# A change to a kernel

A Trainium2 kernel in raw Bass. Each change is traced through the code before it is run; then its result is given, and at the end why.

## The inputs

The reference program's inputs, by name, type and shape:

~~~text
x: float32 [8, 128, 256]
fside_S2_0: float32 [128]
ctx_2048: float32 [8, 128, 256]
L0_attn_Wq: float32 [256, 256]
L0_attn_bq: float32 [256]
L0_attn_Bq: float32 [16, 256]
L0_attn_Aq: float32 [256, 16]
L0_attn_Wk: float32 [256, 256]
L0_attn_bk: float32 [256]
L0_attn_Bk: float32 [16, 256]
L0_attn_Ak: float32 [256, 16]
L0_attn_Wv: float32 [256, 256]
L0_attn_bv: float32 [256]
L0_attn_Bv: float32 [16, 256]
L0_attn_Av: float32 [256, 16]
L0_attn_Wo: float32 [256, 256]
L0_attn_bo: float32 [256]
L0_attn_Bo: float32 [16, 256]
L0_attn_Ao: float32 [256, 16]
L0_xattn_k: float32 [16, 256]
L0_ffn_wg: float32 [256, 8]
L0_ffn_w1: float32 [8, 128, 256]
L0_ffn_w2: float32 [8, 256, 128]
~~~

## The kernel

This version passes the check below. Parts that the changes do not touch are left out, as marked.

~~~python
from contextlib import ExitStack
import concourse.bass as bass
from concourse import mybir
F32 = mybir.dt.float32
F32R = mybir.dt.float32r
I32 = mybir.dt.int32
ALU = mybir.AluOpType
ACT = mybir.ActivationFunctionType
AX = mybir.AxisListType
B = 8
S = 128
D = 256
C = D // 128
HEADS, HD = 16, 16
GROUPS = 4
GH = HEADS // GROUPS
RANK = 16
LORA = 8.0 / RANK
SCALE = HD ** -0.5
NH = 16
CH = S // NH
E, TOP, HID = 8, 4, 128
EPS = 1e-5
NEWTON = 3
NEWTON_OPS = 1 + 4 * NEWTON
MATS = 4
Q, K, V, O = range(MATS)
HALVES = 2
HB = B // HALVES
CONV_BUFS = 4
TOEP_SLOTS = CONV_BUFS
EXPERT_BUFS = 4
HID_BUFS = 4
WARM = 13
AHEAD = 2
FFN_W = C * E * HID + E * D
W_PARTS = 8
W_PART = FFN_W // W_PARTS
IDENT, BLOCK, HMASK, TRI, CONSTS = 0, 128, 256, 264, 328
def program(nc, x, xT, ctx_rows, ctx_cols, WT, loraB, loraA, bqk, bvo, skip_bias, toep, ffnT, wgT, consts, out):
    with ExitStack() as stack:
        def sb(name, shape, dt=F32):
            return stack.enter_context(nc.sbuf_tensor(name, shape, dt))
        def sem(name):
            return stack.enter_context(nc.semaphore(name))
# ... lines 46 to 65 left out
        earlier = const_sb[:, TRI:TRI + E * E]
# ... lines 67 to 81 left out
        x2 = x_sb
# ... lines 83 to 97 left out
        x2T = kM[:, 0].rearrange("p c e w s -> p c (e w s)")
        x2T_hi = sb("x2T_hi", [128, C, B * S], F32R)
        x2T_lo = sb("x2T_lo", [128, C, B * S], F32R)
        gateT = sb("gateT", [E, B * S])
        gate = sb("gate", [S, B, E])
        above = sb("above", [S, B, E * E])
        ties = sb("ties", [S, B, E * E])
        rank = sb("rank", [S, B, E])
        chosen = sb("chosen", [S, B, E])
        top = sb("top", [S, B])
        soft = sb("soft", [S, B, E])
        total = sb("total", [S, B])
        weight = sb("weight", [S, B, E])
# ... lines 111 to 114 left out
        bank = [stack.enter_context(nc.psum_tensor(f"bank{i}", [128, 512], F32)) for i in range(8)]
# ... lines 116 to 120 left out
        ps_gates_T, ps_gates = (ps_hidden[1], ps_turn[0]), (ps_expert[3], ps_turn[1])
# ... lines 122 to 141 left out
        kv_ready, conv_done, z_ready, mixT_ready = sem("kv_ready"), sem("conv_done"), sem("z_ready"), sem("mixT_ready")
        mix_done, x2_summed, x2_ready = sem("mix_done"), sem("x2_summed"), sem("x2_ready")
        x2T_done, x2T_ready, gateT_done, gateT_ready, gate_done, gating, gate_exp = (
            sem("x2T_done"), sem("x2T_ready"), sem("gateT_done"), sem("gateT_ready"), sem("gate_done"),
            sem("gating"), sem("gate_exp"))
# ... lines 147 to 149 left out
        final_ready = sem("final_ready")
        def half(n):
            return slice(HB * n, HB * n + HB)
        def w1(t, c, e):
            return t[:, c * E * HID + e * HID:c * E * HID + (e + 1) * HID]
        def w2(t, e):
            return t[:, C * E * HID + e * D:C * E * HID + (e + 1) * D]
        block = stack.enter_context(nc.Block())
        @block.sync
        def _(sp):
            sp.dma_start(loraB_sb, loraB).then_inc(ld_lora, 16)
            sp.dma_start(loraA_sb, loraA).then_inc(ld_lora, 16)
            sp.dma_start(w_sb[:, Q:V], WT[:, Q:V]).then_inc(ld_w[0], 16)
            sp.dma_start(xT_sb[:, 0], xT[0]).then_inc(ld_xT[0], 16)
            sp.dma_start(w_sb[:, V:], WT[:, V:]).then_inc(ld_w[1], 16)
            sp.dma_start(xT_sb[:, 1], xT[1]).then_inc(ld_xT[1], 16)
            sp.dma_start(x_sb[:], x.rearrange("b s d -> s b d")).then_inc(ld_x, 16)
            sp.dma_start(ctx_r[:], ctx_rows.rearrange("b s d -> s b d")).then_inc(ld_ctx, 16)
            sp.dma_start(ctx_c[:], ctx_cols).then_inc(ld_ctx, 16)
            for u in range(TOEP_SLOTS):
                sp.dma_start(toep_sb[:, u], toep[u]).then_inc(ld_toep[u], 16)
            sp.dma_start(wg_sb[:], wgT).then_inc(ld_wg, 16)
            sp.dma_start(ffn_sb[:], ffnT[:, 0:FFN_W // 2]).then_inc(ld_ffn, 16)
            with sp.Fori(2, B - 1, 2) as i:
                for slot in range(2):
                    sp.wait_ge(v_done, i + slot - 1)
                    sp.dma_start(xT_sb[:, slot], xT[bass.ds(i + slot, 1)].rearrange("o p c s -> (o p) c s")
                                 ).then_inc(ld_xT[slot], 16)
            sp.wait_ge(w_lo_ready, W_PARTS // 2)
            sp.dma_start(ffn_sb[:], ffnT[:, FFN_W // 2:]).then_inc(ld_ffn, 16)
            for n in range(HALVES):
                with sp.Fori(TOEP_SLOTS if n == 0 else 0, NH - TOEP_SLOTS + 1, TOEP_SLOTS) as i:
                    for u in range(TOEP_SLOTS):
                        sp.wait_ge(conv_done, NH * n + i + u - TOEP_SLOTS + 1)
                        sp.dma_start(toep_sb[:, u], toep[bass.ds(i + u, 1)].rearrange("o p k m -> (o p) k m")
                                     ).then_inc(ld_toep[u], 16)
            with sp.Fori(0, B) as b:
                sp.wait_ge(final_ready, b + 1)
                sp.dma_start(out[bass.ds(b, 1)].rearrange("o s d -> (o s) d"),
                             final[:, bass.ds(b, 1), :].rearrange("s o d -> s (o d)")).then_inc(stored, 16)
            sp.wait_ge(stored, 16 * B)
        @block.scalar
        def _(act):
            act.dma_start(const_sb[:], consts).then_inc(ld_const, 16)
            act.dma_start(bqk_sb[:], bqk).then_inc(ld_small, 16)
            act.dma_start(bvo_sb[:], bvo.partition_broadcast(128)).then_inc(ld_small, 16)
            act.dma_start(skip_sb[:], skip_bias).then_inc(ld_small, 16)
            def qk_out(b, slot):
                act.wait_ge(qk_done, b + 1)
                for c in range(C):
                    for m, buf in ((Q, qT), (K, kT)):
                        nc.scalar.activation(buf[:, slot, c], ps_qk[:, (2 * c + m) * S:(2 * c + m + 1) * S],
                                             ACT.Identity, bias=bqk_sb[:, m, c:c + 1]).then_inc(qk_ready, 1)
            def exp(G, par, first=False):
                act.wait_ge(shifted_ready, G + 1)
                if not first:
                    act.wait_ge(turned_done, G - 1)
                nc.scalar.activation(probs[:, par], shifted[:, par], ACT.Exp, scale=SCALE).then_inc(probs_ready, 1)
            def turned_out(G, par, first=False):
                act.wait_ge(turned_done, G + 1)
                if not first:
                    act.wait_ge(pv_done, G - 1)
                nc.scalar.copy(probsT[:, par], ps_turned[par][:]).then_inc(probsT_ready, 1)
            def vT_out(b):
                act.wait_ge(vT_done, b + 1)
                nc.scalar.copy(vT[:, bass.ds(b, 1)].rearrange("p o c s -> p (o c s)"), ps_v[:, D:2 * D]
                               ).then_inc(vT_ready, 1)
            def weights_hi(part, second):
                nc.scalar.copy(ffn_hi[:, bass.ds(W_PART * part, W_PART)],
                               ffn_sb[:, bass.ds(W_PART * (part - W_PARTS // 2 * second), W_PART)]).then_inc(w_hi_ready, 1)
            def step(b, slot, before=2, last=False, part=None):
                for g in range(GROUPS):
                    G = GROUPS * b + g
                    exp(G, g % 2, before == 0 and g < 2)
                    if g == 0 and not last:
                        if before:
                            act.wait_ge(scores_done, GROUPS * b)
                            act.wait_ge(kM_ready, 4 * b)
                        qk_out(b + 1, 1 - slot)
                    if g == GROUPS - 1 and before == 2:
                        vT_out(b - 2)
                    turned_out(G, g % 2, before == 0 and g < 2)
                    if g == 2 and part is not None:
                        weights_hi(part, 0)
            act.wait_ge(warm_ready, 1)
            nc.scalar.activation(warmed[:], warm[:, 0:1], ACT.Exp)
            act.wait_ge(ld_small, 48)
            qk_out(0, 0)
            step(0, 0, before=0)
            act.wait_ge(ld_ctx, 32)
            nc.scalar.activation(skip_ctx[:].rearrange("p b d -> p (b d)"), ctx_r[:].rearrange("p b d -> p (b d)"),
                                 ACT.Copy, scale=skip_sb[:, 0:1]).then_inc(skip_ready, 1)
            step(1, 1, before=1)
            act.wait_ge(ld_ffn, 16)
            with act.Fori(2, B - 3, 2) as i:
                step(i, 0, part=i - 2)
                step(i + 1, 1, part=i - 1)
            step(B - 2, 0)
            step(B - 1, 1, last=True)
            vT_out(B - 2)
            act.wait_ge(ld_ffn, 32)
            weights_hi(W_PARTS // 2, 1)
            vT_out(B - 1)
            for part in range(W_PARTS // 2 + 1, W_PARTS):
                weights_hi(part, 1)
            def x2_norm(n):
                act.wait_ge(offset_ready if n == 0 else offset_here, 1)
                for q in range(HB):
                    nc.scalar.activation(x2[:, HB * n + q], x2[:, HB * n + q], ACT.Identity, bias=offset[:, q:q + 1],
                                         scale=rstd[:, q:q + 1]).then_inc(x2_ready, 1)
            def x2T_out(n):
                for q in range(2):
                    pair = 2 * n + q
                    act.wait_ge(x2T_done, pair + 1)
                    for t in (x2T, x2T_hi):
                        nc.scalar.copy(t[:].rearrange("p c (b s) -> p c b s", b=B)[:, :, 2 * pair:2 * pair + 2, :],
                                       ps_turn[q][:].rearrange("p (b c s) -> p c b s", b=2, c=C)).then_inc(x2T_ready, 1)
            def gateT_out(n):
                act.wait_ge(gateT_done, n + 1)
                nc.scalar.copy(gateT[:, n * 512:(n + 1) * 512], ps_gates_T[n][0:E, :]).then_inc(gateT_ready, 1)
            def gate_exponent(n):
                act.wait_ge(gating, GATING_OPS * n + GATE_SHIFTED)
                nc.scalar.activation(soft[:, half(n)], soft[:, half(n)], ACT.Exp).then_inc(gate_exp, 1)
            def relu(k, e, first=False):
                act.wait_ge(h_done, k + 1)
                if not first:
                    act.wait_ge(h_split, k - HID_BUFS + 1)
                    act.wait_ge(expert_done, k - HID_BUFS + 1)
                for t in (hT, hT_hi):
                    nc.scalar.activation(t[:, e % HID_BUFS], ps_hidden[e % 2][:, 0:2 * S], ACT.Relu).then_inc(h_ready, 1)
            x2_norm(0)
            x2T_out(0)
            gateT_out(0)
            for e in range(E):
                relu(e, e, e < HID_BUFS)
                if e == 1:
                    gate_exponent(0)
            x2_norm(1)
            x2T_out(1)
            gateT_out(1)
            for e in range(AHEAD):
                relu(E + e, e)
            gate_exponent(1)
            with act.Fori(1, B // 2 - 1) as p:
                for e in range(AHEAD, E + AHEAD):
                    relu(E * p + e, e % E)
            for e in range(AHEAD, E):
                relu(E * (B // 2 - 1) + e, e)
        @block.gpsimd
        def _(pool):
            nc.gpsimd.memset(ones[:], 0.0).then_inc(cleared, 1)
            nc.gpsimd.memset(vz[:], 0.0).then_inc(cleared, 1)
            nc.gpsimd.memset(minus_half[:], -0.5).then_inc(cleared, 1)
            nc.gpsimd.memset(three_halves[:], 1.5).then_inc(cleared, 1)
            nc.gpsimd.memset(minus_one[:], -1.0).then_inc(cleared, 1)
            pool.wait_ge(cleared, 1)
            nc.gpsimd.memset(ones[:, 0, 0:HD], 1.0).then_inc(cleared, 1)
            nc.gpsimd.memset(ones[:, 1, HD:2 * HD], 1.0).then_inc(cleared, 1)
            def mask_keys(b, slot):
                for c in range(C):
                    pool.wait_ge(qk_ready, 4 * b + 2 * c + 2)
                    for e in range(2):
                        nc.gpsimd.tensor_tensor(
                            kM[:, slot, c, e], kT[:, slot, c].unsqueeze(1).to_broadcast([128, GH, S]),
                            head_mask[:, e].unsqueeze(2).to_broadcast([128, GH, S]), ALU.mult).then_inc(kM_ready, 1)
            def inverse_root(call, n, steps=range(NEWTON)):
                done = NEWTON_OPS * call
                v, hv, a, y = nw_v[:, 0:n], nw_h[:, 0:n], nw_a[:, 0:n], rstd[:, 0:n]
                if 0 in steps:
                    pool.wait_ge(guessed, call + 1)
                    nc.gpsimd.tensor_tensor(hv, v, minus_half[:, 0:n], ALU.mult).then_inc(newton, 1)
                for k in steps:
                    at = done + 1 + 4 * k
                    pool.wait_ge(newton, at)
                    nc.gpsimd.tensor_tensor(a, y, y, ALU.mult).then_inc(newton, 1)
                    pool.wait_ge(newton, at + 1)
                    nc.gpsimd.tensor_tensor(a, a, hv, ALU.mult).then_inc(newton, 1)
                    pool.wait_ge(newton, at + 2)
                    nc.gpsimd.tensor_tensor(a, a, three_halves[:, 0:n], ALU.add).then_inc(newton, 1)
                    pool.wait_ge(newton, at + 3)
                    nc.gpsimd.tensor_tensor(y, y, a, ALU.mult).then_inc(newton, 1)
            def row_offset(call):
                pool.wait_ge(newton, NEWTON_OPS * (call + 1))
                nc.gpsimd.tensor_tensor(offset[:], moments[:, :, 0], rstd[:], ALU.mult).then_inc(offset_mult, 1)
                pool.wait_ge(offset_mult, 1)
                nc.gpsimd.tensor_tensor(offset[:], offset[:], minus_one[:], ALU.mult).then_inc(offset_ready, 1)
            def base(b, slot):
                pool.wait_ge(direct_ready, b + 1)
                row = x1[:, bass.ds(b, 1), :].rearrange("p o d -> p (o d)")
                nc.gpsimd.tensor_tensor(row, x1_now[:, slot], direct[:, bass.ds(b, 1), :].rearrange("p o d -> p (o d)"),
                                        ALU.add).then_inc(base_ready, 1)
            def products(n, h, slot, first=False):
                k = NH * n + h
                if not first:
                    pool.wait_ge(conv_done, k - CONV_BUFS + 1)
                shape = [128, HB * C, CH, CH]
                at = lambda t: t[:, half(n), :, bass.ds(CH * h, CH)].rearrange("p b c i -> p (b c) i")
                nc.gpsimd.tensor_tensor(
                    kv[:, slot].rearrange("p (m i j) -> p m i j", i=CH, j=CH), at(vT).unsqueeze(3).to_broadcast(shape),
                    at(ctx_c).unsqueeze(2).to_broadcast(shape), ALU.mult).then_inc(kv_ready, 1)
            pool.wait_ge(ld_const, 16)
            mask_keys(0, 0)
            mask_keys(1, 1)
            def with_bias(b):
                one = x_sb[:, bass.ds(b, 1), :].rearrange("p o d -> p (o d)")
                nc.gpsimd.tensor_tensor(one, one, bvo_sb[:, 1], ALU.add).then_inc(xb_ready, 1)
            def gate_direct(b, slot):
                pool.wait_ge(x1_ready, b + 1)
                nc.gpsimd.tensor_tensor(gated[:, bass.ds(b, 1), :].rearrange("p o d -> p (o d)"), x1_now[:, slot],
                                        skip_ctx[:, bass.ds(b, 1), :].rearrange("p o d -> p (o d)"), ALU.mult
                                        ).then_inc(gated_ready, 1)
            def weights_lo(part, second):
                pool.wait_ge(w_hi_ready, part + 1)
                cut = bass.ds(W_PART * part, W_PART)
                whole = ffn_sb[:, bass.ds(W_PART * (part - W_PARTS // 2 * second), W_PART)]
                nc.gpsimd.tensor_tensor(ffn_lo[:, cut], whole, ffn_hi[:, cut].bitcast(F32), ALU.subtract
                                        ).then_inc(w_lo_ready, 1)
            pool.wait_ge(ld_x, 16)
            pool.wait_ge(ld_small, 48)
            with_bias(0)
            pool.wait_ge(cleared, 7)
            def step(b, slot, before=2, last=False, part=None):
                if not last:
                    pool.wait_ge(scores_done, GROUPS * b)
                    mask_keys(b + 1, 1 - slot)
                with_bias(b)
                if before == 2:
                    gate_direct(b - 2, slot)
                inverse_root(b - 1, 1)
                if part is not None:
                    weights_lo(part, 0)
                if before == 2:
                    base(b - 2, slot)
            step(1, 1, before=1)
            pool.wait_ge(skip_ready, 1)
            with pool.Fori(2, B - 3, 2) as i:
                step(i, 0, part=i - 2)
                step(i + 1, 1, part=i - 1)
            step(B - 2, 0)
            pool.wait_ge(ld_ctx, 32)
            pool.wait_ge(vT_ready, HB)
            products(0, 0, 0, True)
            products(0, 1, 1, True)
# ... lines 393 to 397 left out
            products(0, 5, 1)
            inverse_root(B - 1, 1, (0,))
            products(0, 6, 2)
            inverse_root(B - 1, 1, range(1, NEWTON))
            base(B - 2, 0)
            products(0, 7, 3)
            gate_direct(B - 1, 1)
            with pool.Fori(8, NH - 3, CONV_BUFS) as i:
                for u in range(CONV_BUFS):
                    products(0, i + u, u)
            base(B - 1, 1)
            pool.wait_ge(vT_ready, B)
            with pool.Fori(0, NH // CONV_BUFS - 1) as i:
                for u in range(CONV_BUFS):
                    products(1, CONV_BUFS * i + u, u)
                weights_lo(i + W_PARTS // 2, 1)
            inverse_root(B, HB)
            row_offset(B)
            for u in range(CONV_BUFS):
                products(1, NH - CONV_BUFS + u, u)
            weights_lo(W_PARTS - 1, 1)
            def split_x2T(pair):
                pool.wait_ge(x2T_ready, 2 * pair + 2)
                at = lambda t: t[:, :, 2 * S * pair:2 * S * (pair + 1)]
                nc.gpsimd.tensor_tensor(at(x2T_lo), at(x2T), at(x2T_hi).bitcast(F32), ALU.subtract).then_inc(x2T_split, 1)
            def split_hidden(k, e, first=False):
                pool.wait_ge(h_ready, 2 * k + 2)
                if not first:
                    pool.wait_ge(expert_done, k - HID_BUFS + 1)
                u = e % HID_BUFS
                nc.gpsimd.tensor_tensor(hT_lo[:, u], hT[:, u], hT_hi[:, u].bitcast(F32), ALU.subtract).then_inc(h_split, 1)
            split_x2T(0)
            split_x2T(1)
            for e in range(E):
                split_hidden(e, e, e < HID_BUFS)
            split_x2T(2)
            split_x2T(3)
            with pool.Fori(1, B // 2) as p:
                for e in range(E):
                    split_hidden(E * p + e, e)
                    if 3 <= e < 3 + NEWTON:
                        inverse_root(B + p, 2, (e - 3,))
        @block.vector
        def _(dve):
            def row(t, b):
                return t[:, bass.ds(b, 1), :].rearrange("p o d -> p (o d)")
            def statistics(rows, here=False):
                n = len(rows)
                dve.drain()
                for u, r in enumerate(rows):
                    nc.vector.bn_stats(stats[:, u], r)
                dve.drain()
                for u in range(n):
                    nc.vector.bn_aggr(moments[:, u], stats[:, u])
                dve.drain()
                v, y = nw_v[:, 0:n], rstd[:, 0:n]
                nc.vector.tensor_scalar(v, moments[:, 0:n, 1], EPS, None, ALU.add)
                dve.drain()
                first_guess = nc.vector.tensor_scalar(y.bitcast(I32), v.bitcast(I32), -0.5, float(0x5F3759DF), ALU.mult,
                                                      ALU.add)
                if here:
                    root_here(n)
                else:
                    first_guess.then_inc(guessed, 1)
            rooting = [0]
            def root_here(n):
                def link(ins):
                    rooting[0] += 1
                    ins.then_inc(rooted, 1)
                    dve.wait_ge(rooted, rooting[0])
                hv, a, y = nw_h[:, 0:n], nw_a[:, 0:n], rstd[:, 0:n]
                nc.vector.tensor_scalar(hv, moments[:, 0:n, 1], EPS, -0.5, ALU.add, ALU.mult)
                dve.drain()
                for _ in range(NEWTON):
                    link(nc.vector.tensor_tensor(a, y, y, ALU.mult))
                    link(nc.vector.tensor_tensor(a, a, hv, ALU.mult))
                    link(nc.vector.scalar_tensor_tensor(out=y, in0=a, scalar=1.5, in1=y, op0=ALU.add, op1=ALU.mult))
            def layernorm(call, rows, outs, ready):
                if call is not None:
                    dve.wait_ge(newton, NEWTON_OPS * (call + 1))
                for u, (r, o) in enumerate(zip(rows, outs)):
                    nc.vector.tensor_scalar(o, r, moments[:, u, 0:1], rstd[:, u:u + 1], ALU.subtract,
                                            ALU.mult).then_inc(ready, 1)
            nc.vector.memset(warm[:], 0.0).then_inc(warm_ready, 1)
            for m in range(MATS):
                dve.wait_ge(ld_w[m // 2], 16)
                dve.wait_ge(lora_done, m + 1)
                nc.vector.scalar_tensor_tensor(
                    out=w_sb[:, m].rearrange("p c d -> p (c d)"), in0=ps_lora[m][:], scalar=LORA,
                    in1=w_sb[:, m].rearrange("p c d -> p (c d)"), op0=ALU.mult, op1=ALU.add).then_inc(w_ready, 1)
            def v_out(b, slot):
                dve.wait_ge(v_done, b + 1)
                for e in range(2):
                    cut = lambda t: t.rearrange("p (c w e d) -> p c w e d", c=C, w=GH, e=2)[:, :, :, e, :]
                    nc.vector.tensor_tensor(vz[:, slot, :, e, :, HD * e:HD * (e + 1)], cut(ps_v[:, 0:D]),
                                            cut(bvo_sb[:, 0]), ALU.add).then_inc(v_ready, 1)
            def shift(G, par, first=False):
                dve.wait_ge(scores_done, G + 1)
                scores = ps_scores[par][:].rearrange("p (h k) -> p h k", h=GH)
                nc.vector.tensor_reduce(rowmax[:, par], scores, AX.X, ALU.max).then_inc(max_ready, 1)
                dve.wait_ge(max_ready, G + 1)
                if not first:
                    dve.wait_ge(probs_ready, G - 1)
                nc.vector.tensor_tensor(shifted[:, par].rearrange("p (h k) -> p h k", h=GH), scores,
                                        rowmax[:, par].unsqueeze(2).to_broadcast([S, GH, S]),
                                        ALU.subtract).then_inc(shifted_ready, 1)
            def normalise(b):
                dve.wait_ge(pv_done, GROUPS * b + GROUPS)
                nc.vector.reciprocal(inv_sum[:].rearrange("p c s -> p (c s)"), ps_attn[:, D:2 * D]).then_inc(inv_ready, 1)
                dve.wait_ge(inv_ready, b + 1)
                nc.vector.tensor_tensor(attnT[:].rearrange("p c s -> p (c s)"), ps_attn[:, 0:D],
                                        inv_sum[:].rearrange("p c s -> p (c s)"), ALU.mult).then_inc(attnT_ready, 1)
            def residual(b):
                dve.wait_ge(o_done, b + 1)
                nc.vector.tensor_tensor(row(x1, b), ps_o[:, 0:D], row(x_sb, b), ALU.add).then_inc(x1_summed, 1)
                statistics([row(x1, b)])
            def direct_out(b):
                dve.wait_ge(blocks_done, b + 1)
                nc.vector.tensor_tensor(row(direct, b), ps_o[:, D:2 * D], row(ctx_r, b), ALU.mult
                                        ).then_inc(direct_ready, 1)
            def step(b, slot, before=2, last=False):
                G = GROUPS * b
# ... lines 520 to 545 left out
            def query(n, h, k, par, first=False):
                dve.wait_ge(conv_done, k + 1)
                if not first:
                    dve.wait_ge(mixT_ready, k - 1)
                nc.vector.tensor_tensor(
                    z[:, par % 2].rearrange("p (m i j) -> p m i j", i=CH, j=CH),
                    ps_conv[par][:].rearrange("p (m i j) -> p m i j", i=CH, j=CH),
                    ctx_c[:, half(n), :, bass.ds(CH * h, CH)].rearrange("p b c i -> p (b c) i").unsqueeze(3)
                    .to_broadcast([128, HB * C, CH, CH]), ALU.mult).then_inc(z_ready, 1)
            def gather(n, h, k, par):
                dve.wait_ge(z_ready, k + 1)
                nc.vector.tensor_reduce(
                    mixT[:, half(n), :, bass.ds(CH * h, CH)].rearrange("p b c i -> p (b c) i"),
                    z[:, par % 2].rearrange("p (m i j) -> p m j i", i=CH, j=CH), AX.X, ALU.add).then_inc(mixT_ready, 1)
            def two_heads(n, h, u):
                k = NH * n + h
                first = isinstance(k, int) and k == 0
                query(n, h, k, u, first)
                query(n, h + 1, k + 1, u + 1, first)
                gather(n, h, k, u)
                gather(n, h + 1, k + 1, u + 1)
# ... lines 567 to 576 left out
            direct_out(B - 1)
            with dve.Fori(2 * CONV_BUFS, NH - 3, CONV_BUFS) as i:
                two_heads(0, i, 0)
                two_heads(0, i + 2, 2)
            def x2_sum(pair):
                dve.wait_ge(mix_done, pair + 1)
                for b in (2 * pair, 2 * pair + 1):
                    dve.wait_ge(base_ready, b + 1)
                    nc.vector.tensor_tensor(x2[:, b], ps_turn[b // 2 % 2][:, (b % 2) * D:(b % 2 + 1) * D], x1[:, b],
                                            ALU.add).then_inc(x2_summed, 1)
            two_heads(1, 0, 0)
            two_heads(1, 2, 2)
            x2_sum(0)
            x2_sum(1)
            statistics([x2[:, b] for b in range(HB)])
            with dve.Fori(CONV_BUFS, NH - 7, CONV_BUFS) as i:
                two_heads(1, i, 0)
                two_heads(1, i + 2, 2)
            two_heads(1, NH - 4, 0)
            two_heads(1, NH - 2, 2)
            def gates(n):
                count = [GATING_OPS * n]
                def issue(ins, reads_next=None):
                    count[0] += 1
                    ins.then_inc(gating, 1)
                    if reads_next is not None:
                        dve.wait_ge(gating, GATING_OPS * n + reads_next)
                def link(ins):
                    issue(ins, count[0] + 1 - GATING_OPS * n)
                h = half(n)
                full, pair = [S, HB, E], [S, HB, E, E]
                four = lambda t: t[:, h].rearrange("p b (e f) -> p b e f", e=E)
                theirs = gate[:, h].unsqueeze(2).to_broadcast(pair)
                own = gate[:, h].unsqueeze(3).to_broadcast(pair)
                dve.wait_ge(gate_done, n + 1)
                link(nc.vector.tensor_copy(gate[:, h].rearrange("p b e -> p (b e)"), ps_gates[n][:, 0:HB * E]))
                issue(nc.vector.tensor_reduce(top[:, h], gate[:, h], AX.X, ALU.max))
                issue(nc.vector.tensor_tensor(four(above), theirs, own, ALU.is_gt))
                issue(nc.vector.tensor_tensor(four(ties), theirs, own, ALU.is_equal), 2)
                issue(nc.vector.tensor_tensor(soft[:, h], gate[:, h], top[:, h].unsqueeze(2).to_broadcast(full),
                                              ALU.subtract), 4)
                link(nc.vector.tensor_tensor(ties[:, h], ties[:, h], earlier.unsqueeze(1).to_broadcast([S, HB, E * E]),
                                             ALU.mult))
                link(nc.vector.tensor_tensor(above[:, h], above[:, h], ties[:, h], ALU.add))
                link(nc.vector.tensor_reduce(rank[:, h], four(above), AX.X, ALU.add))
                issue(nc.vector.tensor_scalar(chosen[:, h], rank[:, h], float(TOP), None, ALU.is_lt))
                dve.wait_ge(gate_exp, n + 1)
                link(nc.vector.scalar_tensor_tensor(out=soft[:, h], in0=rank[:, h], scalar=float(TOP), in1=soft[:, h],
                                                    op0=ALU.is_lt, op1=ALU.mult))
                link(nc.vector.tensor_reduce(total[:, h], soft[:, h], AX.X, ALU.add))
                link(nc.vector.reciprocal(total[:, h], total[:, h]))
                link(nc.vector.tensor_tensor(soft[:, h], soft[:, h], total[:, h].unsqueeze(2).to_broadcast(full), ALU.mult))
                link(nc.vector.scalar_tensor_tensor(out=weight[:, h], in0=soft[:, h], scalar=1.0, in1=soft[:, h],
                                                    op0=ALU.add, op1=ALU.subtract))
                link(nc.vector.tensor_tensor(weight[:, h], weight[:, h], chosen[:, h], ALU.mult))
            def combine(p, e, first=False):
                k = E * p + e
                dve.wait_ge(expert_done, k + 1)
                for u in range(2):
                    if not first:
                        dve.wait_ge(combined, 2 * k + u - 1)
                    nc.vector.scalar_tensor_tensor(
                        out=row(x2, 2 * p + u), in0=ps_expert[e % EXPERT_BUFS][:, u * D:(u + 1) * D],
                        scalar=row(weight, 2 * p + u)[:, e:e + 1], in1=row(x2, 2 * p + u),
                        op0=ALU.mult, op1=ALU.add).then_inc(combined, 1)
            def finish(p, here=False):
                layernorm(None if here else B + 1 + p, [row(x2, 2 * p + u) for u in range(2)],
                          [row(final, 2 * p + u) for u in range(2)], final_ready)
            x2_sum(2)
            gates(0)
            for e in range(E):
                combine(0, e, e == 0)
                if e == 1:
                    x2_sum(3)
                    statistics([x2[:, b] for b in range(HB, B)], here=True)
                    nc.vector.scalar_tensor_tensor(out=offset[:], in0=moments[:, :, 0], scalar=-1.0, in1=rstd[:],
                                                   op0=ALU.mult, op1=ALU.mult).then_inc(offset_here, 1)
            gates(1)
            with dve.Fori(1, B // 2) as p:
                statistics([row(x2, 2 * (p - 1)), row(x2, 2 * (p - 1) + 1)])
                for e in range(E):
                    combine(p, e)
                    if e == 5:
                        finish(p - 1)
            statistics([x2[:, B - 2], x2[:, B - 1]], here=True)
            finish(B // 2 - 1, here=True)
        @block.tensor
        def _(pe):
            mm = nc.tensor.matmul
            turn_block = nc.tensor.transpose
            pe.wait_ge(warm_ready, 1)
            for _ in range(WARM):
                mm(bank[0][:, 0:S], warm[:], warm[:], start=True, stop=True)
            pe.wait_ge(ld_lora, 32)
            def lora(m):
                for c in range(C):
                    last = mm(ps_lora[m][:, c * D:(c + 1) * D], loraB_sb[:, m, c * 128:(c + 1) * 128], loraA_sb[:, m],
                              start=True, stop=True)
                last.then_inc(lora_done, 1)
            def project_qk(b, slot, first=False):
                pe.wait_ge(ld_xT[slot], 8 * (b - slot) + 16)
                if not first:
                    pe.wait_ge(qk_ready, 4 * b)
                for c in range(C):
                    for m in (Q, K):
                        at = 2 * c + m
                        for d in range(C):
                            last = mm(ps_qk[:, at * S:(at + 1) * S], w_sb[:, m, d, c * 128:(c + 1) * 128],
                                      xT_sb[:, slot, d], start=(d == 0), stop=(d == C - 1))
                last.then_inc(qk_done, 1)
            def project_v(b, slot, first=False):
                if not first:
                    pe.wait_ge(v_ready, 2 * b)
                for d in range(C):
                    last = mm(ps_v[:, 0:D], xT_sb[:, slot, d], w_sb[:, V, d], start=(d == 0), stop=(d == C - 1))
                last.then_inc(v_done, 1)
            def scores(b, g, slot, first=False):
                c, e = g // 2, g % 2
                if e == 0:
                    pe.wait_ge(qk_ready, 4 * b + 2 * c + 1)
                pe.wait_ge(kM_ready, 4 * b + 2 * c + e + 1)
                if not first:
                    pe.wait_ge(shifted_ready, GROUPS * b + g - 1)
                mm(ps_scores[e][:], qT[:, slot, c], kM[:, slot, c, e].rearrange("p w s -> p (w s)"), start=True,
                   stop=True).then_inc(scores_done, 1)
            def turn(G, par, first=False):
                pe.wait_ge(probs_ready, G + 1)
                if not first:
                    pe.wait_ge(probsT_ready, G - 1)
                for n in range(GH):
                    last = turn_block(ps_turned[par][:, n * S:(n + 1) * S], probs[:, par, n * S:(n + 1) * S], ident)
                last.then_inc(turned_done, 1)
            def weigh(b, g, slot, first=False):
                c, e = g // 2, g % 2
                G = GROUPS * b + g
# ... lines 712 to 724 left out
            def project_o(b):
                pe.wait_ge(attnT_ready, b + 1)
                for c in range(C):
                    last = mm(ps_o[:, 0:D], attnT[:, c], w_sb[:, O, c], start=(c == 0), stop=(c == C - 1))
                last.then_inc(o_done, 1)
            def turn_x1(b, slot, v_before):
                pe.wait_ge(v_ready, 2 * v_before)
                pe.wait_ge(x1_ready, b + 1)
                for c in range(C):
                    last = turn_block(ps_v[:, D + c * 128:D + (c + 1) * 128],
                                      x1_now[:, slot, c * 128:(c + 1) * 128], ident)
                last.then_inc(vT_done, 1)
            def convolve(k, slot, first=False):
                pe.wait_ge(ld_toep[slot], 4 * (k - slot) + 16)
                pe.wait_ge(kv_ready, k + 1)
                if not first:
                    pe.wait_ge(z_ready, k - CONV_BUFS + 1)
                near, far = toep_sb[:, slot, 0], toep_sb[:, slot, 1]
                chunk = lambda t, c: t.rearrange("p (b c n) -> p b c n", b=HB, c=C)[:, :, c]
                mm(ps_conv[slot][:], near, kv[:, slot], start=True, stop=False)
                mm(chunk(ps_conv[slot][:], 1), far, chunk(kv[:, slot], 0), start=False, stop=True).then_inc(conv_done, 1)
            def sum_channels(b, x1_before):
                pe.wait_ge(gated_ready, b + 1)
                pe.wait_ge(x1_summed, x1_before)
                mm(ps_o[:, D:2 * D], block_ones, gated[:, bass.ds(b, 1), :].rearrange("p o d -> p (o d)"),
                   start=True, stop=True).then_inc(blocks_done, 1)
# ... lines 751 to 805 left out
            sum_channels(B - 1, B)
            with pe.Fori(2 * CONV_BUFS, NH - 3, CONV_BUFS) as i:
                for u in range(CONV_BUFS):
                    convolve(i + u, u)
            def turn_mix(pair):
                for b in (2 * pair, 2 * pair + 1):
                    for c in range(C):
                        at = (b % 2) * D + c * 128
                        last = turn_block(ps_turn[b // 2 % 2][:, at:at + 128], mixT[:, b, c], ident)
                last.then_inc(mix_done, 1)
            def turn_x2(n):
                for b in range(HB * n, HB * n + HB):
                    pe.wait_ge(x2_ready, b + 1)
                    for c in range(C):
                        at = (b % 2) * D + c * 128
                        last = turn_block(ps_turn[b // 2 % 2][:, at:at + 128], x2[:, b, c * 128:(c + 1) * 128], ident)
                    if b % 2:
                        last.then_inc(x2T_done, 1)
            def gate_columns(n):
                pe.wait_ge(x2T_ready, 4 * n + 4)
                for c in range(C):
                    last = mm(ps_gates_T[n][0:E, :], wg_sb[:, c], x2T[:, c, n * 512:(n + 1) * 512], start=(c == 0),
                              stop=(c == C - 1))
                last.then_inc(gateT_done, 1)
            def gate_rows(n):
                pe.wait_ge(gateT_ready, n + 1)
                for q in range(HB):
                    b = HB * n + q
                    last = turn_block(ps_gates[n][:, q * E:(q + 1) * E], gateT[:, b * S:(b + 1) * S], ident[0:E, 0:E])
                last.then_inc(gate_done, 1)
            for u in range(CONV_BUFS):
                convolve(NH + u, u)
            pe.wait_ge(mixT_ready, NH)
            pe.wait_ge(vT_ready, B)
            pe.wait_ge(direct_ready, B)
            turn_mix(0)
            turn_mix(1)
            with pe.Fori(CONV_BUFS, NH - 7, CONV_BUFS) as i:
                for u in range(CONV_BUFS):
                    convolve(NH + i + u, u)
# ... lines 846 to 849 left out
            def passes(out, hi, lo, rhs_hi, rhs_lo, start, stop):
                mm(out, lo, rhs_hi, start=start, stop=False)
                mm(out, hi, rhs_lo, start=False, stop=False)
                return mm(out, hi, rhs_hi, start=False, stop=stop)
            def hidden(p, e, first=False):
                k = E * p + e
                if e == 0:
                    pe.wait_ge(x2T_split, p + 1)
                if not first:
                    pe.wait_ge(h_ready, 2 * k - 2)
                for c in range(C):
                    at = lambda t: t[:, c, bass.ds(2 * S * p, 2 * S)]
                    last = passes(ps_hidden[e % 2][:, 0:2 * S], w1(ffn_hi, c, e), w1(ffn_lo, c, e), at(x2T_hi), at(x2T_lo),
                                  c == 0, c == C - 1)
                last.then_inc(h_done, 1)
            def expert(p, e, first=False):
                k = E * p + e
                pe.wait_ge(h_split, k + 1)
                if not first:
                    pe.wait_ge(combined, 2 * (k - EXPERT_BUFS) + 2)
                for u in range(2):
                    at = lambda t: t[:, e % HID_BUFS, u * S:(u + 1) * S]
                    last = passes(ps_expert[e % EXPERT_BUFS][:, u * D:(u + 1) * D], at(hT_hi), at(hT_lo), w2(ffn_hi, e),
                                  w2(ffn_lo, e), True, True)
                last.then_inc(expert_done, 1)
            def pair_of_entries(p, first=False, last=False):
                for e in range(E):
                    if e + AHEAD < E:
                        hidden(p, e + AHEAD)
                    elif not last:
                        hidden(p + 1, e + AHEAD - E)
                    if first and e == 6:
                        turn_x2(1)
                    if first and e == 3:
                        pe.wait_ge(gating, 1)
                    expert(p, e, first and e < EXPERT_BUFS)
                    if first and e == 6:
                        gate_columns(1)
                    if first and e == 7:
                        gate_rows(1)
            pe.wait_ge(ld_wg, 16)
            gate_columns(0)
            pe.wait_ge(mixT_ready, 2 * NH)
            turn_mix(B // 4)
            gate_rows(0)
            turn_mix(B // 4 + 1)
            pe.wait_ge(w_lo_ready, B)
            hidden(0, 0, True)
            hidden(0, 1, True)
            pair_of_entries(0, first=True)
            with pe.Fori(1, B // 2 - 1) as p:
                pair_of_entries(p)
            pair_of_entries(B // 2 - 1, last=True)
GATE_SHIFTED = 5
GATING_OPS = 15
INS = ["x", "xT", "ctx_rows", "ctx_cols", "WT", "loraB", "loraA", "bqk", "bvo", "skip_bias", "toep", "ffnT", "wgT",
       "consts"]
def kernel(**inputs):
    import numpy as np
    import concourse.bacc as bacc
    from concourse.bass_utils import run_bass_kernel_spmd
    a = {k: np.asarray(v) for k, v in inputs.items()}
    x, ctx = a["x"], a["ctx_2048"]
    names = "qkvo"
    chunked = lambda t: t.reshape(C, 128, -1).transpose(1, 0, 2)
    k = a["L0_xattn_k"]
    padded = np.zeros((NH, 128 + D), k.dtype)
    padded[:, 128:] = k
    m, l = np.arange(128)[:, None], np.arange(128)[None, :]
    toep = np.stack([padded[:, 128 + 128 * part + l - m] for part in range(2)], axis=2)
    consts = np.zeros((128, CONSTS), np.float32)
    p = np.arange(128)
    consts[p, IDENT + p] = 1
    consts[:, BLOCK:BLOCK + 128] = p[:, None] // CH == p[None, :] // CH
    for e in range(2):
        for w in range(GH):
            consts[:, HMASK + GH * e + w] = p // HD == 2 * w + e
    ex = np.arange(E)
    consts[:, TRI:TRI + E * E] = (ex[None, :] < ex[:, None]).reshape(-1)[None, :]
    arrays = {
        "x": x,
# ... lines 931 to 947 left out
    args = [nc.dram_tensor(f"in_{n}", arrays[f"in_{n}"].shape, mybir.dt.from_np(arrays[f"in_{n}"].dtype),
                           kind="ExternalInput").ap() for n in INS]
    out = nc.dram_tensor("out", (B, S, D), F32, kind="ExternalOutput").ap()
# ... lines 951 to 954 left out
~~~

## The check

Each version is built for the chip and then run in the instruction-level simulator with its race detector on. The run must end, and the outputs must be finite and agree with the reference within bounds. A version can fail by a data race, a semaphore race, a deadlock, NaN or inf, wrong values, a read of memory that it has not written, or a refusal by the build. The simulator fills memory that was never written with NaN and refuses most reads of bytes that still belong to an earlier tile. The race detector takes semaphore waits and drains, with what follows from them, as order. Queue order serves between TensorE's matmuls and transposes, except in the row-tile case below; on another engine it does not order a compute instruction's write after an earlier compute instruction's read, whatever the distance. It also counts as data races, when nothing orders them, two engines on one PSUM bank and 32-partition quadrant, reads included; two matmuls from different row tiles of one tiling mode into one bank and quadrant; and two Pool instructions in which different Q7 cores both read or both write the same 16 partitions, the cores being counted from each operand's start partition. A wait on an engine's compute instruction covers its earlier compute instructions. Most reads of SBUF or PSUM bytes last written under another tensor's name are refused, padding included.

## Change 1, to the kernel above

~~~diff
--- before.py
+++ after.py
@@ -258,10 +258,10 @@
                     nc.scalar.activation(x2[:, HB * n + q], x2[:, HB * n + q], ACT.Identity, bias=offset[:, q:q + 1],
                                          scale=rstd[:, q:q + 1]).then_inc(x2_ready, 1)
             def x2T_out(n):
-                for q in range(2):
-                    pair = 2 * n + q
-                    act.wait_ge(x2T_done, pair + 1)
-                    for t in (x2T, x2T_hi):
+                for t in (x2T, x2T_hi):
+                    for q in range(2):
+                        pair = 2 * n + q
+                        act.wait_ge(x2T_done, pair + 1)
                         nc.scalar.copy(t[:].rearrange("p c (b s) -> p c b s", b=B)[:, :, 2 * pair:2 * pair + 2, :],
                                        ps_turn[q][:].rearrange("p (b c s) -> p c b s", b=2, c=C)).then_inc(x2T_ready, 1)
             def gateT_out(n):
@@ -285,10 +285,10 @@
                 if e == 1:
                     gate_exponent(0)
             x2_norm(1)
+            relu(E, 0)
             x2T_out(1)
+            relu(E + 1, 1)
             gateT_out(1)
-            for e in range(AHEAD):
-                relu(E + e, e)
             gate_exponent(1)
             with act.Fori(1, B // 2 - 1) as p:
                 for e in range(AHEAD, E + AHEAD):
@@ -417,7 +417,7 @@
                 products(1, NH - CONV_BUFS + u, u)
             weights_lo(W_PARTS - 1, 1)
             def split_x2T(pair):
-                pool.wait_ge(x2T_ready, 2 * pair + 2)
+                pool.wait_ge(x2T_ready, 4 * (pair // 2) + 3 + pair % 2)
                 at = lambda t: t[:, :, 2 * S * pair:2 * S * (pair + 1)]
                 nc.gpsimd.tensor_tensor(at(x2T_lo), at(x2T), at(x2T_hi).bitcast(F32), ALU.subtract).then_inc(x2T_split, 1)
             def split_hidden(k, e, first=False):
@@ -430,13 +430,19 @@
             split_x2T(1)
             for e in range(E):
                 split_hidden(e, e, e < HID_BUFS)
+            split_hidden(E, 0)
             split_x2T(2)
+            split_hidden(E + 1, 1)
             split_x2T(3)
-            with pool.Fori(1, B // 2) as p:
-                for e in range(E):
-                    split_hidden(E * p + e, e)
-                    if 3 <= e < 3 + NEWTON:
-                        inverse_root(B + p, 2, (e - 3,))
+            with pool.Fori(1, B // 2 - 1) as p:
+                for e in range(2, E + 2):
+                    split_hidden(E * p + e, e % E)
+                    if 4 <= e < 4 + NEWTON:
+                        inverse_root(B + p, 2, (e - 4,))
+            for e in range(2, E):
+                split_hidden(E * (B // 2 - 1) + e, e)
+                if 4 <= e < 4 + NEWTON:
+                    inverse_root(B + B // 2 - 1, 2, (e - 4,))
         @block.vector
         def _(dve):
             def row(t, b):
@@ -594,41 +600,56 @@
                 two_heads(1, i + 2, 2)
             two_heads(1, NH - 4, 0)
             two_heads(1, NH - 2, 2)
-            def gates(n):
-                count = [GATING_OPS * n]
-                def issue(ins, reads_next=None):
-                    count[0] += 1
-                    ins.then_inc(gating, 1)
-                    if reads_next is not None:
-                        dve.wait_ge(gating, GATING_OPS * n + reads_next)
-                def link(ins):
-                    issue(ins, count[0] + 1 - GATING_OPS * n)
+            full, every_pair = [S, HB, E], [S, HB, E, E]
+            def four(t, n):
+                return t[:, half(n)].rearrange("p b (e f) -> p b e f", e=E)
+            def issue(ins):
+                ins.then_inc(gating, 1)
+            def settled(n, count):
+                dve.wait_ge(gating, GATING_OPS * n + count)
+            def gate_order(n):
                 h = half(n)
-                full, pair = [S, HB, E], [S, HB, E, E]
-                four = lambda t: t[:, h].rearrange("p b (e f) -> p b e f", e=E)
-                theirs = gate[:, h].unsqueeze(2).to_broadcast(pair)
-                own = gate[:, h].unsqueeze(3).to_broadcast(pair)
+                theirs = gate[:, h].unsqueeze(2).to_broadcast(every_pair)
+                own = gate[:, h].unsqueeze(3).to_broadcast(every_pair)
                 dve.wait_ge(gate_done, n + 1)
-                link(nc.vector.tensor_copy(gate[:, h].rearrange("p b e -> p (b e)"), ps_gates[n][:, 0:HB * E]))
+                issue(nc.vector.tensor_copy(gate[:, h].rearrange("p b e -> p (b e)"), ps_gates[n][:, 0:HB * E]))
+                settled(n, 1)
                 issue(nc.vector.tensor_reduce(top[:, h], gate[:, h], AX.X, ALU.max))
-                issue(nc.vector.tensor_tensor(four(above), theirs, own, ALU.is_gt))
-                issue(nc.vector.tensor_tensor(four(ties), theirs, own, ALU.is_equal), 2)
+                issue(nc.vector.tensor_tensor(four(above, n), theirs, own, ALU.is_gt))
+                settled(n, 2)
                 issue(nc.vector.tensor_tensor(soft[:, h], gate[:, h], top[:, h].unsqueeze(2).to_broadcast(full),
-                                              ALU.subtract), 4)
-                link(nc.vector.tensor_tensor(ties[:, h], ties[:, h], earlier.unsqueeze(1).to_broadcast([S, HB, E * E]),
-                                             ALU.mult))
-                link(nc.vector.tensor_tensor(above[:, h], above[:, h], ties[:, h], ALU.add))
-                link(nc.vector.tensor_reduce(rank[:, h], four(above), AX.X, ALU.add))
+                                              ALU.subtract))
+                issue(nc.vector.tensor_tensor(four(ties, n), theirs, own, ALU.is_equal))
+            def gate_rank(n):
+                h = half(n)
+                settled(n, 5)
+                issue(nc.vector.tensor_tensor(ties[:, h], ties[:, h], earlier.unsqueeze(1).to_broadcast([S, HB, E * E]),
+                                              ALU.mult))
+                settled(n, 6)
+                issue(nc.vector.tensor_tensor(above[:, h], above[:, h], ties[:, h], ALU.add))
+                settled(n, 7)
+                issue(nc.vector.tensor_reduce(rank[:, h], four(above, n), AX.X, ALU.add))
+            def gate_soft(n):
+                h = half(n)
+                settled(n, 8)
                 issue(nc.vector.tensor_scalar(chosen[:, h], rank[:, h], float(TOP), None, ALU.is_lt))
                 dve.wait_ge(gate_exp, n + 1)
-                link(nc.vector.scalar_tensor_tensor(out=soft[:, h], in0=rank[:, h], scalar=float(TOP), in1=soft[:, h],
-                                                    op0=ALU.is_lt, op1=ALU.mult))
-                link(nc.vector.tensor_reduce(total[:, h], soft[:, h], AX.X, ALU.add))
-                link(nc.vector.reciprocal(total[:, h], total[:, h]))
-                link(nc.vector.tensor_tensor(soft[:, h], soft[:, h], total[:, h].unsqueeze(2).to_broadcast(full), ALU.mult))
-                link(nc.vector.scalar_tensor_tensor(out=weight[:, h], in0=soft[:, h], scalar=1.0, in1=soft[:, h],
-                                                    op0=ALU.add, op1=ALU.subtract))
-                link(nc.vector.tensor_tensor(weight[:, h], weight[:, h], chosen[:, h], ALU.mult))
+                issue(nc.vector.scalar_tensor_tensor(out=soft[:, h], in0=rank[:, h], scalar=float(TOP), in1=soft[:, h],
+                                                     op0=ALU.is_lt, op1=ALU.mult))
+                settled(n, 10)
+                issue(nc.vector.tensor_reduce(total[:, h], soft[:, h], AX.X, ALU.add))
+                settled(n, 11)
+                issue(nc.vector.reciprocal(total[:, h], total[:, h]))
+            def gate_weight(n):
+                h = half(n)
+                settled(n, 12)
+                issue(nc.vector.tensor_tensor(soft[:, h], soft[:, h], total[:, h].unsqueeze(2).to_broadcast(full), ALU.mult))
+                settled(n, 13)
+                issue(nc.vector.scalar_tensor_tensor(out=weight[:, h], in0=soft[:, h], scalar=1.0, in1=soft[:, h],
+                                                     op0=ALU.add, op1=ALU.subtract))
+                settled(n, 14)
+                issue(nc.vector.tensor_tensor(weight[:, h], weight[:, h], chosen[:, h], ALU.mult))
+                settled(n, 15)
             def combine(p, e, first=False):
                 k = E * p + e
                 dve.wait_ge(expert_done, k + 1)
@@ -643,7 +664,10 @@
                 layernorm(None if here else B + 1 + p, [row(x2, 2 * p + u) for u in range(2)],
                           [row(final, 2 * p + u) for u in range(2)], final_ready)
             x2_sum(2)
-            gates(0)
+            gate_order(0)
+            gate_rank(0)
+            gate_soft(0)
+            gate_weight(0)
             for e in range(E):
                 combine(0, e, e == 0)
                 if e == 1:
@@ -651,12 +675,23 @@
                     statistics([x2[:, b] for b in range(HB, B)], here=True)
                     nc.vector.scalar_tensor_tensor(out=offset[:], in0=moments[:, :, 0], scalar=-1.0, in1=rstd[:],
                                                    op0=ALU.mult, op1=ALU.mult).then_inc(offset_here, 1)
-            gates(1)
-            with dve.Fori(1, B // 2) as p:
-                statistics([row(x2, 2 * (p - 1)), row(x2, 2 * (p - 1) + 1)])
+            gate_order(1)
+            combine(1, 0)
+            gate_rank(1)
+            combine(1, 1)
+            gate_soft(1)
+            combine(1, 2)
+            gate_weight(1)
+            statistics([x2[:, 0], x2[:, 1]])
+            for e in range(3, E):
+                combine(1, e)
+            finish(0)
+            with dve.Fori(2, B // 2) as p:
                 for e in range(E):
                     combine(p, e)
-                    if e == 5:
+                    if e == 1:
+                        statistics([row(x2, 2 * (p - 1)), row(x2, 2 * (p - 1) + 1)])
+                    if e == 6:
                         finish(p - 1)
             statistics([x2[:, B - 2], x2[:, B - 1]], here=True)
             finish(B // 2 - 1, here=True)
@@ -822,7 +857,7 @@
                     if b % 2:
                         last.then_inc(x2T_done, 1)
             def gate_columns(n):
-                pe.wait_ge(x2T_ready, 4 * n + 4)
+                pe.wait_ge(x2T_ready, 4 * n + 2)
                 for c in range(C):
                     last = mm(ps_gates_T[n][0:E, :], wg_sb[:, c], x2T[:, c, n * 512:(n + 1) * 512], start=(c == 0),
                               stop=(c == C - 1))
@@ -878,14 +913,13 @@
                         hidden(p, e + AHEAD)
                     elif not last:
                         hidden(p + 1, e + AHEAD - E)
-                    if first and e == 6:
+                    if first and e == 7:
                         turn_x2(1)
                     if first and e == 3:
                         pe.wait_ge(gating, 1)
                     expert(p, e, first and e < EXPERT_BUFS)
-                    if first and e == 6:
+                    if first and e == 7:
                         gate_columns(1)
-                    if first and e == 7:
                         gate_rows(1)
             pe.wait_ge(ld_wg, 16)
             gate_columns(0)
@@ -900,7 +934,7 @@
             with pe.Fori(1, B // 2 - 1) as p:
                 pair_of_entries(p)
             pair_of_entries(B // 2 - 1, last=True)
-GATE_SHIFTED = 5
+GATE_SHIFTED = 4
 GATING_OPS = 15
 INS = ["x", "xT", "ctx_rows", "ctx_cols", "WT", "loraB", "loraA", "bqk", "bvo", "skip_bias", "toep", "ffnT", "wgT",
        "consts"]
~~~

### Trace

1. The hunks, in order.
- `x2T_out`: loops swapped. The order becomes x2T q0, x2T q1, x2T_hi q0, x2T_hi q1. Touches `ps_turn[0]`, `ps_turn[1]`, `x2T_ready`.
- ACT tail: `relu(E, 0)` goes before `x2T_out(1)`, and `relu(E + 1, 1)` before `gateT_out(1)`.
- `split_x2T`: the wait becomes `4 * (pair // 2) + 3 + pair % 2`.
- Pool tail: `split_hidden(8)` and `(9)` go around `split_x2T(2)`, `(3)`; the loop is shifted by two, and the Newton steps sit at e = 4..6.
- DVE `gates` is split in four, with `soft` issued before `ties`.
- DVE tail: combines of pair 1 are interleaved with the gate pieces; statistics and finish move.
- `gate_columns` waits `4 * n + 2` instead of `4 * n + 4`.
- `turn_x2(1)` and `gate_columns(1)` move from e = 6 to e = 7.
- `GATE_SHIFTED` becomes 4.

2. `x2T_ready` values. For n = 0: 1 is x2T from `ps_turn[0]`, 2 is x2T from `ps_turn[1]`, 3 is x2T_hi from `ps_turn[0]`, 4 is x2T_hi from `ps_turn[1]`. For n = 1 they are 5, 6, 7, 8 in the same pattern. The split of pair 0 waits 3, of pair 1 waits 4, of pair 2 waits 7, of pair 3 waits 8. Each covers both x2T and x2T_hi of its pair, so the Pool reads are ordered.

3. Does `gate_columns` read complete data? Of what `x2T_out` writes, it reads only `x2T[:, c, n * 512:(n + 1) * 512]`. Value 2 or 6 means both x2T copies of that half are done. The operand itself is safe.

4. Does the smaller wait lose any protection? The old value 4n + 4 also proved that ACT had finished reading both `ps_turn` banks. The new value leaves the two x2T_hi copies open. So every later PE write to those banks needs checking.

5. For n = 0: `gate_columns(0)` writes `ps_gates_T[0]`, which is `ps_hidden[1]`. Next come `pe.wait_ge(mixT_ready, 2 * NH)` and `turn_mix(B // 4)`, pair 2, batches 4 and 5. Its output is `ps_turn[b // 2 % 2]`, which is `ps_turn[0]` for 4 // 2 = 2. The ACT copy numbered 3 reads that same bank. `mixT_ready` is raised by the DVE `gather`, whose printed chain runs over conv_done and z_ready and carries no x2T_hi copy. The Pool `products` that feed it precede `split_x2T(0)` on that queue. PE has acquired only x2T_ready >= 2. The wait that would carry the whole of `x2T_out(0)` is gateT_ready in `gate_rows(0)`, issued after `turn_mix(B // 4)`. It does cover `turn_mix(B // 4 + 1)` into `ps_turn[1]`. So the write into `ps_turn[0]` is unordered with copy 3, unless PE lines 846 to 849, left out, wait for something later.

6. For n = 1, where all PE lines after that are printed: at e = 7 PE issues `hidden(1, 1)`, `turn_x2(1)`, `expert(0, 7)`, `gate_columns(1)`. `gate_columns(1)` waits x2T_ready >= 6 and writes `ps_gates_T[1][0:E, :]`, and the tuple `(ps_hidden[1], ps_turn[0])` makes that `ps_turn[0]`, partitions 0 to 7, all 512 columns. ACT copy 7, x2T_hi with q = 0, reads `ps_turn[0][:]`, 128 partitions.

7. Could another wait order copy 7 before that write? `expert(0, 7)` waits h_split >= 8 and combined >= 2 * (7 - 4) + 2 = 8. Pool's eighth split precedes `split_x2T(2)`, and DVE's combine of entry 3 waits only expert_done and the previous combines. `hidden(1, 1)` waits h_ready >= 16, which is relu 7, issued by ACT before `x2_norm(1)`. None of these carries value 7. ACT's strict FIFO puts copy 7 right after copy 6, the very increment that releases PE. The write and the read therefore share one bank and quadrant, and overlapping bytes, without order. The Trainium skill's PSUM page says TensorE writing against a ScalarE read on one bank × quadrant is a collision, and that colliding reads return wrong data.

8. `gate_rows(1)` writes `ps_turn[1]` after gateT_ready >= 2. `gateT_out(1)` follows copies 7 and 8 on ACT, and a wait on an engine's compute instruction covers its earlier compute instructions. That bank is closed.

9. Does the moved relu deadlock? `relu(8)` waits h_done >= 9, from `hidden(1, 0)` at e = 6, ahead of `turn_x2(1)`; also h_split >= 5 and expert_done >= 5. `relu(9)` waits h_done >= 10, from `hidden(1, 1)`, also ahead of `turn_x2(1)`. `x2_norm(1)` needs `offset_here`, given after DVE's combine of entry 1. `hidden(2, 0)` first comes in the next trip and needs x2T_split >= 3, available after copy 7. No cycle appears.

10. Pool's new loop: p = 1 gives k = 10..17, p = 2 gives 18..25, and the tail 26..31. With 8 and 9 before, 8 to 31 are covered once each. Newton calls are 9, 10 and 11. DVE guesses for call 9 come after `combine(1, 2)`; Pool needs them after split 12, and `finish(0)` waits newton 130, reached after split 14. `combine(1, 7)` can finish before that. In the p = 2 trip, `finish(1)` follows `combine(2, 6)` and needs Pool's e = 6 step, after split 22; that also closes.

11. Gate counts: copy 1, top 2, above 3, soft 4, ties 5, product 6, sum 7, rank 8, chosen 9, masked soft 10, total 11, reciprocal 12, then 13, 14, 15. `soft` is preceded by `settled(n, 2)`, covering `top`; ACT's exponent waits for 4, the subtraction. Each later piece waits for its producer. `gate_weight` ends at 15, so the second round starts from 15. The interleaved `combine(1, 0..2)` use weight rows 2 and 3, from half 0. These hold.

12. The moved statistics of rows 0 and 1 follow `combine(0, 7)` and drain first. `rstd` and `offset` readers in `x2_norm(1)` precede the gate_done that `gate_order(1)` waited for, through x2_ready and PE. This also holds.

13. Ranking: the first candidate in time is step 5, `turn_mix(B // 4)` on `ps_turn[0]`, subject to the unprinted PE lines. Step 7 stands on printed lines alone: `gate_columns(1)` writes the bank that x2T_hi is still to be copied from. Both are of the same kind, a PSUM data race from the lowered wait. The race should be reported before any value comparison matters.

Verdict before the run: it fails with a data race (chance of passing: 3 in 100).

### Result

The version failed with a data race.

~~~text
PsumBankConflict: PSUM bank conflict (core 0): PE WRITE(bank6) and the earlier Activation READ(bank6) both use PSUM bank 6, partitions 0-31, and nothing orders them: the earlier instruction is Activation instruction #125 and engine PE is only synchronized with Activation instructions through #124.
Prior Instruction I-490 : ACT TensorCopy wait:S[x2T_done]>=1 out=[dt.float32r@x2T_hi_set:[[2048, 128], [1024, 2], [1, 256]]] in=[dt.float32@bank6_set:[[512, 128], [128, 2], [256, 2], [1, 128]]]  update:S[x2T_ready]++1
Current Instruction I-3433 :  PE Matmult wait:S[mixT_ready]>=32 out=[dt.float32@bank6_set:[[512, 128], [1, 128]]] in=[dt.float32@const_sb_set:[[328, 128], [1, 128]], dt.float32@vT_set+1024:[[2048, 128], [1, 128]]] start_tensor_calc=True stop_tensor_calc=True is_transpose=True tile_size=(128, 128) tile_position=(0, 0) 
~~~

## Trying a fix

Step 5 found this fault: instruction I-3433, held only by mixT_ready >= 32, is turn_mix(B // 4) writing bank 6, ps_turn[0]; I-490, Activation #125, is copy 3, and PE knows Activation only through #124. Step 7's gate_columns(1) needs count 7 likewise.

~~~diff
--- before.py
+++ after.py
@@ -858,5 +858,5 @@
                         last.then_inc(x2T_done, 1)
             def gate_columns(n):
-                pe.wait_ge(x2T_ready, 4 * n + 2)
+                pe.wait_ge(x2T_ready, 5 * n + 2)
                 for c in range(C):
                     last = mm(ps_gates_T[n][0:E, :], wg_sb[:, c], x2T[:, c, n * 512:(n + 1) * 512], start=(c == 0),
@@ -925,4 +925,5 @@
             gate_columns(0)
             pe.wait_ge(mixT_ready, 2 * NH)
+            pe.wait_ge(x2T_ready, 3)
             turn_mix(B // 4)
             gate_rows(0)
~~~

Count 3 orders copy 3 before turn_mix(B // 4); gate_columns(0) keeps count 2 and gate_columns(1) gets 7, which ends the last read of ps_turn[0]. ps_turn[1] stays covered by gateT_ready. ACT reaches copies 3 and 7 with no further PE work, so neither wait should deadlock. The remaining risk is a fault in the moved gates, statistics or splits that the first race hid; the recounts of steps 9 to 12 hold. Chance of passing: 88 in 100.

The patched version passed the check.

The pass confirms that count 3 closes the named pair; the patched version was not run on a chip. The patch cures both races. `gate_columns(1)` at 7 stands on the code, since no run tested it alone. Its overlap with copy 7, and that of `turn_mix(B // 4)` with copy 3, are given up. Placing that turn after `gate_rows(0)` would serve too. "the recounts of steps 9 to 12 hold" is false: `combine(1, 7)` cannot finish before newton 130.

## Why change 1 failed

The deciding rule is the check's: two engines on one bank and quadrant need an order. Before the change, `4 * n + 4` put all four copies of a half before any later TensorE write. The Trainium skill's PSUM page states the same hazard in silicon: a TensorE write against a ScalarE read raises an error and the read mostly returns wrong data. A result on a chip could be wrong if the two overlap (not run).

The trace in hindsight. Step 5 found the named pair; by step 13 the verdict rested on it and on step 7. Its doubt about left-out PE lines is settled: nothing there covers copy 3.

Step 10 is false where it says "`combine(1, 7)` can finish before that". That combine waits expert_done >= 16, and `expert(1, 7)` waits h_split >= 16. Pool issues split 15 after the last Newton operations of call 9, and a wait on an engine's compute instruction covers its earlier compute instructions, so newton 130 comes first. No deadlock follows either way.

The second fault, steps 6 and 7, was reported by no run: the failing run shows only the earlier pair. By the code the patched version lacks it: `5 * n + 2` is 7 for n = 1, and covers copy 7.

To carry over. When a semaphore wait is lowered because its own operand is ready sooner, list what else the old value proved finished, PSUM bank reads included. Then check each later conflicting access, on the waiting engine or on one ordered through it, for another wait that covers them.
